# A change to a kernel

A Trainium2 kernel in raw Bass. Each change is traced through the code before it is run; then its result is given, and at the end why.

## The inputs

From the reference program:

~~~python
kernel_name = 'mk_macaron_d2_jaxref_r8_e247c4'
~~~

The reference program's inputs, by name, type and shape:

~~~text
L0_attn_x: float32 [4, 1024, 128]
L0_attn_router_w: float32 [128, 4]
L0_attn_in_w: float32 [4, 128, 772]
L0_attn_conv_w: float32 [4, 512, 4]
L0_attn_conv_b: float32 [4, 512]
L0_attn_dt_bias: float32 [4, 4]
L0_attn_A_log: float32 [4, 4]
L0_attn_D_skip: float32 [4, 4]
L0_attn_norm_w: float32 [4, 256]
L0_attn_out_w: float32 [4, 256, 128]
L0_ffn_w1s: float32 [128, 512]
L0_ffn_w2s: float32 [128, 512]
L0_ffn_w3s: float32 [512, 128]
L0_ffn_W1: float32 [8, 128, 512]
L0_ffn_W2: float32 [8, 128, 512]
L0_ffn_W3: float32 [8, 512, 128]
L0_ffn_Wg: float32 [128, 8]
L1_attn_w_q: float32 [16, 128]
L1_attn_b_q: float32 [16]
L1_attn_w_k: float32 [16, 128]
L1_attn_b_k: float32 [16]
L1_ffn_W1: float32 [8, 128, 512]
L1_ffn_b1: float32 [8, 512]
L1_ffn_W2: float32 [8, 512, 128]
L1_ffn_b2: float32 [8, 128]
L1_ffn_Wg: float32 [128, 8]
L1_ffn_bg: float32 [8]
~~~

## The kernel

This version passes the check below. Parts that the changes do not touch are left out, as marked.

~~~python
import numpy as np
import concourse.bass as bass
from concourse import mybir
from contextlib import ExitStack
F32 = mybir.dt.float32
BF16 = mybir.dt.bfloat16
I32 = mybir.dt.int32
U32 = mybir.dt.uint32
ALU = mybir.AluOpType
ACT = mybir.ActivationFunctionType
AX = mybir.AxisListType
ds = bass.ds
STAGES = ("ffn0", "mamba", "ffn0", "ffn1", "attn", "ffn1")
P = 128
D = 128
BATCH, SEQ = 4, 1024
TOK = BATCH * SEQ
NT = TOK // P
GRP = 4
NG = NT // GRP
# ... lines 21 to 27 left out
MEH = ME * MH
NM = ME + MEH
TAPS = 4
QK = 16
# ... lines 32 to 34 left out
        self.sem = ctx.enter_context(nc.semaphore(name))
# ... lines 36 to 41 left out
class Bench:
# ... lines 43 to 45 left out
    def sb(self, name, shape, dt=F32):
        return self.ctx.enter_context(self.nc.sbuf_tensor(name, shape, dt))
# ... lines 48 to 77 left out
def rounds(eng, n, lag, ring, step, fetch=None):
# ... lines 79 to 81 left out
    for t in range(lag):
        step(fixed(t), lambda behind: fetch(t, 1, behind)[0])
    with eng.Fori(0, full) as i:
        held = {}
        def ahead(q):
            def expert(behind):
                if behind not in held:
                    held[behind] = fetch(i * ring + lag, ring, behind)
# ... lines 90 to 94 left out
    for t in range(lag + full * ring, n + lag):
        step(fixed(t), lambda behind: fetch(t, 1, behind)[0])
def prepare(k, router, nr, loads, keep_rows):
    with ExitStack() as stack:
        back = k.scope(stack)("back", [P, NG, k.pending, GRP, D]) if k.pending else None
        normalised(k, back, router, nr, loads, keep_rows)
def normalised(k, back, router, nr, loads, keep_rows):
    nc = k.nc
    top, x, xn = k.pending, k.x, k.xn
# ... lines 104 to 107 left out
    transposed, xt_copied, routed, logits_kept = (
# ... lines 109 to 111 left out
    xnT, stat, mv, rstd = k.xnT, k.stat, k.mv, k.rstd
    rows = k.xn_rows.rearrange("(p t) d -> p t d", t=NT)
    ps_t, ps_r = k.ps[:, 0:2, :], k.ps[:, 2:4, :]
    k.start()
    with nc.Block() as block:
        @block.vector
        def _(dve):
            V = nc.vector
            def statistics(g):
                r = g % 2
                take_back(k, dve, g, top, back, returned)
                for j in range(GRP):
                    ins = V.bn_stats(stat[:, r, j, :], x[:, (g * GRP + j) * D:(g * GRP + j + 1) * D])
                ins.then_inc(own.sem, 1)
                dve.wait_ge(own.sem, own.at(g + 1))
                for j in range(GRP):
                    ins = V.bn_aggr(mv[:, r, j, :], stat[:, r, j, :])
                ins.then_inc(var_ready.sem, 1)
            def normalise(g):
                r = g % 2
                dve.wait_ge(rstd_ready.sem, rstd_ready.at(g + 1))
                for j in range(GRP):
                    t = g * GRP + j
                    ins = V.tensor_scalar(xn[:, t, :], x[:, t * D:(t + 1) * D],
                                          mv[:, r, j, 0:1], rstd[:, r, j:j + 1], ALU.subtract, ALU.mult)
                ins.then_inc(xn_ready.sem, 1)
            for g in range(NG + 1):
                if g < NG:
                    statistics(g)
# ... lines 141 to 153 left out
        def _(sp):
            bring_back(k, sp, top, back, returned)
            for dst, src in loads:
                sp.dma_start(dst, src, allow_slow_non_contiguous=True).then_inc(weights_in.sem, 16)
            if keep_rows:
                for g in range(NG):
                    sp.wait_ge(xn_ready.sem, xn_ready.at(g + 1))
                    sp.dma_start(rows[:, g * GRP:(g + 1) * GRP, :], xn[:, g * GRP:(g + 1) * GRP, :]).then_inc(stored.sem, 16)
# ... lines 162 to 164 left out
        def _(pe):
            def transpose(g):
                r = g % 2
                pe.wait_ge(xn_ready.sem, xn_ready.at(g + 1))
                pe.wait_ge(xt_copied.sem, xt_copied.at(g - 1))
                for j in range(GRP):
                    ins = nc.tensor.transpose(ps_t[:, r, j * P:(j + 1) * P], xn[:, g * GRP + j, :], k.ident[:, :])
                ins.then_inc(transposed.sem, 1)
            def score(g):
                r = g % 2
                pe.wait_ge(xt_copied.sem, xt_copied.at(g + 1))
                pe.wait_ge(logits_kept.sem, logits_kept.at(g - 1))
                for j in range(GRP):
                    ins = nc.tensor.matmul(ps_r[:, r, j * nr:(j + 1) * nr], xnT[:, (g * GRP + j) * P:(g * GRP + j + 1) * P],
                                           router, start=True, stop=True)
                ins.then_inc(routed.sem, 1)
            for g in range(NG + 1):
                if g < NG:
                    transpose(g)
                if g and nr:
                    score(g - 1)
        @block.scalar
        def _(act):
            def copy(g):
                act.wait_ge(transposed.sem, transposed.at(g + 1))
                nc.scalar.copy(xnT[:, g * GRP * P:(g + 1) * GRP * P], ps_t[:, g % 2, :]).then_inc(xt_copied.sem, 1)
            def keep(g):
                act.wait_ge(routed.sem, routed.at(g + 1))
                nc.scalar.copy(k.logits[:, g * GRP * nr:(g + 1) * GRP * nr], ps_r[:, g % 2, 0:GRP * nr]
                               ).then_inc(logits_kept.sem, 1)
            for g in range(NG + 1):
                if g < NG:
                    copy(g)
# ... lines 198 to 200 left out
    for s in (var_ready, rstd_ready, xn_ready, own, pool_own, transposed, xt_copied):
# ... lines 202 to 211 left out
def bring_back(k, sp, top, back, returned):
# ... lines 213 to 215 left out
    for g in range(NG):
        for c in range(top):
            sp.dma_start(back[:, g, c], kept[:, c, g * GRP:(g + 1) * GRP, :]).then_inc(returned[g].sem, 16)
def take_back(k, dve, g, top, back, returned):
# ... lines 220 to 223 left out
    if top == 1:
        xg = k.x[:, g * GRP * D:(g + 1) * GRP * D]
        V.scalar_tensor_tensor(xg, back[:, g, 0].rearrange("p j d -> p (j d)"), 0.5, xg,
# ... lines 227 to 229 left out
    for c in range(top):
        for j in range(GRP):
            t = g * GRP + j
            xt = k.x[:, t * D:(t + 1) * D]
            ins = V.scalar_tensor_tensor(xt, back[:, g, c, j, :], k.gate[:, c, t:t + 1], xt, ALU.mult, ALU.add)
# ... lines 235 to 269 left out
def route_positions(k, do, top):
    V, r4 = k.nc.vector, k.by_expert[4]
    NP = top * NT
    for c in range(top):
        cols = slice(c * NT, (c + 1) * NT)
        do(V.tensor_tensor(r4, k.by_expert[c], k.rt[3][:, :].rearrange("p (e t) -> p t e", e=NE), ALU.mult))
        do(V.tensor_reduce(k.posf[:, cols], r4, AX.X, ALU.add))
# ... lines 277 to 290 left out
def route(k, slots):
# ... lines 292 to 299 left out
    ps_rank, ps_cnt = k.ps[:, 0, 0:NE * NT], k.ps[:, 1, 0:NE * NT]
# ... lines 301 to 355 left out
def match_vector(k, dve, n, slots):
    V, r = k.nc.vector, n % 2
    cols = slice(n * GRP, (n + 1) * GRP)
    dve.wait_ge(k.lanes_put.sem, k.lanes_put.at(n - 1))
    dve.wait_ge(k.tiles_put.sem, k.tiles_put.at(n - 1))
    V.tensor_tensor(k.match[:, r, :, 0:slots], bcast(k.iota_bf[:, 0:slots], 1, GRP), bcast(k.hi[:, cols], 2, slots),
                    ALU.is_equal).then_inc(k.matched.sem, 1)
    dve.wait_ge(k.placed.sem, k.placed.at(n - 1))
    V.tensor_tensor(k.oh_lane[:, r, :, :], bcast(k.iota_bf[:, 0:P], 1, GRP), bcast(k.lo[:, cols], 2, P),
# ... lines 365 to 378 left out
def place_end(k, dve, batches, slots, top):
    V, table, own = k.nc.vector, k.ps[:, 6, 0:2 * slots], k.place_own
# ... lines 381 to 396 left out
def open_table(k, slots):
    k.nc.tensor.matmul(k.ps[:, 6, 0:2 * slots], k.ones_bf[:, :], k.zeros_bf[:, 0:2 * slots], start=True,
                       stop=False, skip_group_check=True)
def place_tensor(k, pe, n, slots):
# ... lines 401 to 403 left out
    for j in range(GRP):
        ins = k.nc.tensor.matmul(k.ps[:, 6, 0:2 * slots], k.oh_lane[:, n % 2, j, :], k.oh_slot[:, n % 2, j, 0:2 * slots],
                                 start=False, stop=False, skip_group_check=True)
    ins.then_inc(k.placed.sem, 1)
def shared(k, shared_loads, expert_loads, slots, early):
# ... lines 409 to 414 left out
    transposed, xt_copied, routed, logits_kept = (
# ... lines 416 to 421 left out
    h1, h2, py = k.ps[:, 0:2, :], k.ps[:, 2:4, :], k.ps[:, 4:6, :]
    ps_s, ps_t = k.ps[:, 6, 0:GRP * NE], k.ps[:, 7, :]
    ps_rank, ps_cnt = k.ps[:, 7, 0:NE * NT], k.ps[:, 7, NE * NT:2 * NE * NT]
    L3 = k.logits[:, 0:NT * NE].rearrange("p (t e) -> p t e", e=NE)
    stat, mv, rstd, x, xn, xnT = k.stat, k.mv, k.rstd, k.x, k.xn, k.xnT
    rows = k.xn_rows.rearrange("(p t) d -> p t d", t=NT)
# ... lines 428 to 432 left out
    with nc.Block() as block:
        @block.vector
        def _(dve):
            V = nc.vector
            do = Chain(dve, route_own)
            def statistics(g):
                r = g % 2
                for j in range(GRP):
                    ins = V.bn_stats(stat[:, r, j, :], x[:, (g * GRP + j) * D:(g * GRP + j + 1) * D])
                ins.then_inc(own.sem, 1)
                dve.wait_ge(own.sem, own.at(g + 1))
                for j in range(GRP):
                    ins = V.bn_aggr(mv[:, r, j, :], stat[:, r, j, :])
                ins.then_inc(var_ready.sem, 1)
            def normalise(g):
                r = g % 2
                dve.wait_ge(rstd_ready.sem, rstd_ready.at(g + 1))
                for j in range(GRP):
                    t = g * GRP + j
                    ins = V.tensor_scalar(xn[:, t, :], x[:, t * D:(t + 1) * D],
                                          mv[:, r, j, 0:1], rstd[:, r, j:j + 1], ALU.subtract, ALU.mult)
                ins.then_inc(xn_ready.sem, 1)
            def inner(u):
                g, b = divmod(u, FB)
# ... lines 457 to 461 left out
            def add(g):
                dve.wait_ge(down_done.sem, down_done.at(g + 1))
                xg = x[:, g * GRP * D:(g + 1) * GRP * D]
                V.scalar_tensor_tensor(xg, py[:, g % 2, :], 0.5, xg, ALU.mult, ALU.add).then_inc(added.sem, 1)
            statistics(0)
            statistics(1)
            normalise(0)
            for g in range(2, 5):
                statistics(g)
                normalise(g - 1)
            for u in range(NU):
# ... lines 473 to 475 left out
                if u in (1, 3):
                    statistics(u // 2 + 6)
                if u == 6:
                    normalise(7)
                if u == 0:
                    statistics(5)
# ... lines 482 to 523 left out
        def _(sp):
# ... lines 525 to 528 left out
            for g in range(NG):
                sp.wait_ge(xn_ready.sem, xn_ready.at(g + 1))
                sp.dma_start(rows[:, g * GRP:(g + 1) * GRP, :], xn[:, g * GRP:(g + 1) * GRP, :]).then_inc(stored.sem, 16)
# ... lines 532 to 534 left out
        def _(pe):
            def turn(g):
                pe.wait_ge(xn_ready.sem, xn_ready.at(g + 1))
                pe.wait_ge(xt_copied.sem, xt_copied.at(g))
                for j in range(GRP):
                    ins = nc.tensor.transpose(ps_t[:, j * P:(j + 1) * P], xn[:, g * GRP + j, :], k.ident[:, :])
                ins.then_inc(transposed.sem, 1)
            def score(g):
                pe.wait_ge(xt_copied.sem, xt_copied.at(g + 1))
                pe.wait_ge(logits_kept.sem, logits_kept.at(g))
                for j in range(GRP):
                    ins = nc.tensor.matmul(ps_s[:, j * NE:(j + 1) * NE], xnT[:, (g * GRP + j) * P:(g * GRP + j + 1) * P],
                                           k.wg0[:, :], start=True, stop=True)
                ins.then_inc(routed.sem, 1)
            def up_block(u):
                g, b = divmod(u, FB)
                if u == 0:
                    pe.wait_ge(shared_in.sem, shared_in.at(len(shared_loads)))
                if b == 0:
                    pe.wait_ge(xt_copied.sem, xt_copied.at(g + 1))
                pe.wait_ge(ready.sem, ready.at(u - 1))
                tokens = xnT[:, g * GRP * P:(g + 1) * GRP * P]
# ... lines 557 to 569 left out
            for u in range(NU):
# ... lines 571 to 573 left out
                if u in SCORE:
                    score(SCORE[u])
# ... lines 576 to 586 left out
        def _(act):
            def copy(g):
                act.wait_ge(transposed.sem, transposed.at(g + 1))
                nc.scalar.copy(xnT[:, g * GRP * P:(g + 1) * GRP * P], ps_t).then_inc(xt_copied.sem, 1)
            def keep(g):
                act.wait_ge(routed.sem, routed.at(g + 1))
                nc.scalar.copy(k.logits[:, g * GRP * NE:(g + 1) * GRP * NE], ps_s).then_inc(logits_kept.sem, 1)
            nc.scalar.activation(k.spare[:, 1:2], k.zero[:, 0:1], ACT.Gelu)
            copy(0)
            for u in range(NU):
# ... lines 597 to 599 left out
                if u in TURN:
                    copy(TURN[u])
# ... lines 602 to 607 left out
    for s in (var_ready, rstd_ready, xn_ready, own, pool_own, transposed, xt_copied, routed, logits_kept, stored):
# ... lines 609 to 617 left out
def experts(k, top, slots, early=0, by_token=False):
# ... lines 619 to 626 left out
    ps_t, py = k.ps[:, 0:2, 0:P], k.ps[:, 6:8, 0:D]
    h1, h2 = (k.ps[:, 2:4, :], k.ps[:, 4:6, :]) if top == 1 else (k.ps[:, 2:6, :], None)
# ... lines 629 to 633 left out
    def reader(engine):
        def fetch(t, count, behind):
            shift = behind % 4
            _, held = nc.values_load_multi_w_load_instructions(
                k.slot_expert[0:1, shift, ds(t - behind + shift, count)], engines=(engine,), min_val=0, max_val=NE - 1,
                skip_runtime_bounds_check_because="the table counts the experts whose first slot lies before a slot")
            return held
        return fetch
    k.start()
    with nc.Block() as block:
# ... lines 644 to 670 left out
        def _(pe):
            def turn(s, q, n):
                pe.wait_ge(gathered[q].sem, gathered[q].at(n + 1))
                pe.wait_ge(gT_ready.sem, gT_ready.at(s - 1))
                nc.tensor.transpose(ps_t[:, q % 2, :], k.rows_in[:, q, :], k.ident[:, :]).then_inc(transposed.sem, 1)
# ... lines 676 to 692 left out
            def down(s, q, n, e):
                pe.wait_ge(inner_ready.sem, inner_ready.at(s + 1))
                pe.wait_ge(y_ready.sem, y_ready.at(s - 1))
                for b in range(FB):
                    ins = nc.tensor.matmul(py[:, q % 2, :], k.inner_slot[:, q % RING, b * P:(b + 1) * P],
                                           w_dn[:, ds(e * (FB * D) + b * D, D)], start=(b == 0), stop=(b == FB - 1))
# ... lines 699 to 708 left out
        def _(act):
            def weights(s, q, n, e):
                act.wait_ge(up_done.sem, up_done.at(s - 1))
                nc.scalar.copy(k.w_slot[:, q % 2, :], w_up[:, ds(e * wide, wide)]).then_inc(weights_ready.sem, 1)
            def rows(s, q, n):
                act.wait_ge(transposed.sem, transposed.at(s + 1))
                act.wait_ge(up_done.sem, up_done.at(s - 1))
                nc.scalar.copy(k.gT[:, q % 2, :], ps_t[:, q % 2, :]).then_inc(gT_ready.sem, 1)
# ... lines 717 to 727 left out
            def step(at, expert):
                if at(0) and top == 2:
                    weights(*at(0), expert(0))
                if at(0):
                    rows(*at(0))
# ... lines 733 to 739 left out
        def _(dve):
# ... lines 741 to 749 left out
            def bias(s, q, n, e):
# ... lines 751 to 767 left out
            def output_biased(s, q, n, e):
# ... lines 769 to 771 left out
                V.tensor_tensor(k.y[:, q, :], py[:, q % 2, :], k.b2[:, ds(e * D, D)], ALU.add
                                ).then_inc(y_ready.sem, 1)
            def step(at, expert):
# ... lines 775 to 780 left out
                        output(*at(4))
                else:
                    if at(1):
                        bias(*at(1), expert(1))
                    if at(2):
                        silu(*at(2), expert(2))
                    if at(4):
                        output_biased(*at(4), expert(4))
            rounds(dve, slots, LEADS, RING, step, reader(mybir.EngineType.DVE))
    for s in (transposed, gT_ready, up_done, act_done, inner_ready, down_done, y_ready):
        s.close(slots)
    weights_ready.close(slots)
    if top == 2:
        biased.close(slots)
    for q in range(AHEAD):
        gathered[q].close((slots - q + AHEAD - 1) // AHEAD)
    for q in range(RING):
        stored[q].close((slots - q + RING - 1) // RING)
    k.pending = top
def attend(k, w):
# ... lines 801 to 807 stand in the diff
    w_turned, w_ready = k.counter("attn_w_turned"), k.counter("attn_w_ready")
    masks, zeros = k.counter("attn_masks"), k.counter("attn_zeros")
    projected, qk_ready = k.counter("attn_projected"), k.counter("attn_qk_ready")
    scored, summed, maxed, expd, turned, pt_ready, mixed, added = (
        k.counter(f"attn_{n}") for n in ("scored", "sum_inverted", "max_ready", "exp_done", "probs_turned",
                                        "probsT_ready", "mixed", "added"))
    own = k.counter("attn_vector_step")
    weights_in, bias_in = k.counter("weights_in", 16), k.counter("attn_bias_in", 16)
    stat_own, pool_own = k.counter("prep_vector_step"), k.counter("prep_pool_step")
    var_ready, rstd_ready, xn_ready, transposed, xt_copied = (
        k.counter(n) for n in ("prep_var_ready", "prep_rstd_ready", "prep_xn_ready", "prep_transposed", "prep_xt_copied"))
    back_counters(k)
    returned = [k.counter(f"attn_fetched{g}", 16, lead=0) for g in range(NG)]
    assert k.pending == 2
    k.pending = 0
    with ExitStack() as stack:
        S = k.scope(stack)
        back = S("back", [P, NG, 2, GRP, D])
        wqk, wT, bqk = S("wqk", [QK, 2, D]), S("wT", [P, 2, HALF]), S("bqk", [P, 2])
        qT, kT = S("qT", [P, TOK]), S("kT", [P, TOK])
        probs, pT = S("probs", [P, KEPT, SEQ]), S("pT", [P, 2, SEQ])
        keep, fill = S("keep", [P, P]), S("fill", [P, P])
        top, nmax, total, inv = S("top", [P, 2]), S("nmax", [P, 2]), S("total", [P, 8]), S("inv", [P, 2])
        shift = S("shift", [P, 2, GRP])
        x, xn, xnT, stat, mv, rstd = k.x, k.xn, k.xnT, k.stat, k.mv, k.rstd
        loads = [(wqk[:, 0, :], w["L1_attn_w_q"]), (wqk[:, 1, :], w["L1_attn_w_k"])]
# ... lines 834 to 851 stand in the diff
        k.start()
        with nc.Block() as block:
            @block.sync
            def _(sp):
                wait(sp, weights_in, len(loads))
                wait(sp, bias_in, len(biases))
            @block.gpsimd
            def _(pool):
                G = nc.gpsimd
                def deviations(g):
                    r = g % 2
                    wait(pool, var_ready, g + 1)
                    wait(pool, xn_ready, g - 1)
                    G.tensor_tensor(rstd[:, r, :], mv[:, r, :, 1], k.eps[:, 0:GRP], ALU.add).then_inc(pool_own.sem, 1)
                    wait(pool, pool_own, g * 3 + 1)
                    G.tensor_tensor(rstd[:, r, :], rstd[:, r, :], k.minus_half[:, 0:GRP], ALU.pow).then_inc(pool_own.sem, 1)
                    wait(pool, pool_own, g * 3 + 2)
                    G.tensor_tensor(shift[:, r, :], rstd[:, r, :], mv[:, r, :, 0], ALU.mult).then_inc(pool_own.sem, 1)
                    wait(pool, pool_own, g * 3 + 3)
                    G.tensor_scalar(shift[:, r, :], shift[:, r, :], -1.0, None, ALU.mult).then_inc(rstd_ready.sem, 1)
                def fetch(g, c):
                    for t in range(g * GRP, (g + 1) * GRP):
                        G.indirect_dma_start(back[:, g, c, t % GRP, :], None, k.y_rows[0:SLOTS2 * P, :],
                                             bass.IndirectOffsetOnAxis(ap=k.pos[:, c * NT + t:c * NT + t + 1], axis=0)
                                             ).then_inc(returned[g].sem, 16)
                G.memset(bqk[:, :], 0.0).then_inc(masks.sem, 1)
                fetch(0, 0)
                fetch(0, 1)
                G.affine_select(out=keep[:, :], in_=k.ones[:, :], compare_op=ALU.is_ge, fill=0.0, base=0,
                                pattern=[[-1, P]], channel_multiplier=1).then_inc(masks.sem, 1)
                wait(pool, masks, 2)
                G.tensor_scalar(fill[:, :], keep[:, :], -1.0, 10000.0 / SCALE, ALU.add, ALU.mult).then_inc(masks.sem, 1)
                fetch(1, 0)
                deviations(0)
                fetch(1, 1)
                fetch(2, 0)
                deviations(1)
                fetch(2, 1)
                for g in range(2, NG):
                    if g + 1 < NG:
                        fetch(g + 1, 0)
                        fetch(g + 1, 1)
                    deviations(g)
            @block.vector
            def _(dve):
                V = nc.vector
                def take(g, c):
                    if c == 0:
                        wait(dve, returned[g], 2 * GRP)
                    else:
                        wait(dve, k.first_added, g + 1)
                    for j in range(GRP):
                        t = g * GRP + j
                        xt = x[:, t * D:(t + 1) * D]
                        ins = V.scalar_tensor_tensor(xt, back[:, g, c, j, :], k.gate[:, c, t:t + 1], xt, ALU.mult, ALU.add)
                    ins.then_inc((k.added if c else k.first_added).sem, 1)
                def statistics(g):
                    r = g % 2
                    wait(dve, k.added, g + 1)
                    wait(dve, xn_ready, g - 1)
                    for j in range(GRP):
                        ins = V.bn_stats(stat[:, r, j, :], x[:, (g * GRP + j) * D:(g * GRP + j + 1) * D])
                    ins.then_inc(stat_own.sem, 1)
                    wait(dve, stat_own, g + 1)
                    for j in range(GRP):
                        ins = V.bn_aggr(mv[:, r, j, :], stat[:, r, j, :])
                    ins.then_inc(var_ready.sem, 1)
# ... lines 919 to 921 left out
                    last = ps_s[r][:, q * P:(q + 1) * P]
                    wait(dve, scored, n + 1)
                    if n == 0:
                        wait(dve, masks, 3)
                    V.tensor_tensor(last, last, keep[:, :], ALU.mult).then_inc(own.sem, 1)
                    wait(dve, own, n * 3 + 1)
                    V.tensor_tensor(last, last, fill[:, :], ALU.add).then_inc(own.sem, 1)
                    wait(dve, own, n * 3 + 2)
                    V.tensor_reduce(top[:, r:r + 1], ps_s[r][:, 0:(q + 1) * P], AX.X, ALU.max).then_inc(own.sem, 1)
                    wait(dve, own, n * 3 + 3)
                    wait(dve, expd, n - 1)
                    V.tensor_scalar(nmax[:, r:r + 1], top[:, r:r + 1], -SCALE, None, ALU.mult).then_inc(maxed.sem, 1)
                def add(n):
                    _, _, t = block_of(n)
                    r = n % 2
                    wait(dve, expd, n + 1)
                    V.reciprocal(inv[:, r:r + 1], total[:, n % 8:n % 8 + 1]).then_inc(summed.sem, 1)
                    wait(dve, mixed, n + 1)
                    wait(dve, summed, n + 1)
# ... lines 941 to 950 stand in the diff
                    if n < N:
                        maximum(n)
                        if group_behind(FIRST, n) is not None:
                            take(group_behind(FIRST, n), 0)
                        if group_behind(SECOND, n) is not None:
                            take(group_behind(SECOND, n), 1)
                        if group_behind(STATISTICS, n) is not None:
                            statistics(group_behind(STATISTICS, n))
                wait(dve, added, N)
            @block.tensor
# ... lines 961 to 978 stand in the diff
                    for c in range(0, (q + 1) * P, 512):
                        width = min(512, (q + 1) * P - c)
                        ins = nc.tensor.matmul(ps_s[n % 2][:, c:c + width], qT[:, t * P:(t + 1) * P],
                                               kT[:, b * SEQ + c:b * SEQ + c + width], start=True, stop=True)
                    ins.then_inc(scored.sem, 1)
                def turn(n):
                    _, q, _ = block_of(n)
                    wait(pe, expd, n + 1)
                    wait(pe, pt_ready, n)
                    for c in range(q + 1):
                        ins = nc.tensor.transpose(ps_t[:, c * P:(c + 1) * P], probs[:, n % KEPT, c * P:(c + 1) * P],
                                                  k.ident[:, :])
                    ins.then_inc(turned.sem, 1)
                def mix(n):
                    b, q, _ = block_of(n)
                    wait(pe, pt_ready, n + 1)
                    wait(pe, added, n)
                    for c in range(q + 1):
                        ins = nc.tensor.matmul(ps_o, pT[:, n % 2, c * P:(c + 1) * P], xn[:, b * QB + c, :],
                                               start=(c == 0), stop=(c == q))
# ... lines 999 to 1014 stand in the diff
                    if n >= MIX:
                        mix(n - MIX)
                    if n < N and group_behind(ROWS, n) is not None:
                        rows(group_behind(ROWS, n))
                    if n < N and group_behind(PROJECT, n) is not None:
                        project(group_behind(PROJECT, n))
            @block.scalar
            def _(act):
                A = nc.scalar
                def norm(g):
                    r = g % 2
                    wait(act, rstd_ready, g + 1)
                    for j in range(GRP):
                        t = g * GRP + j
                        ins = A.activation(xn[:, t, :], x[:, t * D:(t + 1) * D], ACT.Identity,
                                           scale=rstd[:, r, j:j + 1], bias=shift[:, r, j:j + 1])
# ... lines 1031 to 1043 stand in the diff
                    wait(act, maxed, n + 1)
                    wait(act, turned, n - KEPT + 1)
                    wait(act, added, n - 7)
                    A.activation(probs[:, n % KEPT, 0:width], ps_s[n % 2][:, 0:width], ACT.Exp, scale=SCALE,
                                 bias=nmax[:, n % 2:n % 2 + 1], accum_out=total[:, n % 8:n % 8 + 1]).then_inc(expd.sem, 1)
                def copy(n):
                    _, q, _ = block_of(n)
                    width = (q + 1) * P
                    wait(act, turned, n + 1)
                    wait(act, mixed, n - 1)
                    A.copy(pT[:, n % 2, 0:width], ps_t[:, 0:width]).then_inc(pt_ready.sem, 1)
                for dst, src in loads:
                    act.dma_start(dst, src).then_inc(weights_in.sem, 16)
                wait(act, masks, 1)
                for dst, src in biases:
                    act.dma_start(dst, src, allow_slow_non_contiguous=True).then_inc(bias_in.sem, 16)
                A.activation(wT[:, :, :], k.ones[:, :].rearrange("p (a n) -> p a n", a=2), ACT.Copy, scale=0.0
# ... lines 1061 to 1073 stand in the diff
                    if n < N:
                        exponential(n)
                        if group_behind(NORM, n) is not None:
                            norm(group_behind(NORM, n))
                        if group_behind(ROWS, n) is not None:
                            copy_rows(group_behind(ROWS, n))
                        if group_behind(PROJECT, n) is not None:
                            put(group_behind(PROJECT, n))
        weights_in.close(len(loads))
        bias_in.close(len(biases))
        for s in (scored, summed, maxed, expd, turned, pt_ready, mixed, added):
            s.close(N)
        own.close(3 * N)
        w_turned.close(1)
        w_ready.close(2)
        masks.close(3)
        zeros.close(1)
        for s in (projected, qk_ready, stat_own, var_ready, rstd_ready, xn_ready, transposed, xt_copied):
            s.close(NG)
# ... lines 1093 to 1097 left out
def mamba(k, w):
    nc = k.nc
    with ExitStack() as stack:
        S = k.scope(stack)
        m = Weights()
        m.win, m.wout, m.nw = S("win", [P, ME, ZW + CW + MH]), S("wout", [P, ME, 2, D]), S("nw", [P, ME * 2])
# ... lines 1104 to 1110 left out
        m.rows = S("rows", [P, NT * P], BF16)
# ... lines 1112 to 1128 left out
def mamba_units(k, m, S):
    nc = k.nc
    N = NT * MEH
    QUADS = 6 * MEH
    EARLY_PIECES = 6
    NJ = SEQ // P
    NP = BATCH * ME
# ... lines 1136 to 1138 left out
    PIECE = 13
# ... lines 1140 to 1160 left out
    ps_acs, ps_tot = k.ps[:, 4, :], k.ps[:, 5, :]
# ... lines 1162 to 1168 left out
    def piece(n):
        first = 2 if n in (1, 3) else 0
        return k.ps[:, first:first + 2, :].rearrange("p b n -> p (b n)")
    def piece_free(n):
        return n - 1 if n < EARLY_PIECES - 1 else n
    bankZ, bankX, bankL, bankY, bankS, bankYT = (k.ps[:, i, :] for i in range(2, 8))
    bankCB, bankO = bankX[:, 3 * P:4 * P], bankYT[:, ZW:ZW + D]
    heads = lambda t: t.rearrange("p (h d) -> p h d", h=MH)
    third = k.xn[:, :, :].rearrange("p (b j) d -> p b (j d)", b=NB)
# ... lines 1178 to 1181 left out
    def wait(eng, sig, n):
        if n > 0:
            eng.wait_ge(sig.sem, sig.at(n))
    def unit(u):
        pas, j = divmod(u, NJ)
        seq, e = divmod(pas, ME)
# ... lines 1188 to 1192 left out
    FIRST = 2 * EARLY_PIECES - PIECE
    steps = range(FIRST, NU + CLOSE + 1)
    ok = lambda u: 0 <= u < NU
    k.start()
    with nc.Block() as block:
        @block.tensor
        def _(pe):
            def project(n):
                pas, blk = divmod(n, NB)
                seq, e = divmod(pas, ME)
                wait(pe, a["conv"], piece_free(n))
                for half in range(2):
                    ins = nc.tensor.matmul(piece(n)[:, half * 512:(half + 1) * 512],
                                           m.win[:, e, ZW + blk * P:ZW + (blk + 1) * P],
                                           k.xnT[:, seq * SEQ + half * 512:seq * SEQ + (half + 1) * 512],
                                           start=True, stop=True)
                inc(ins, a["proj"])
            def z_unit(u):
                _, e, _, tile = unit(u)
                wait(pe, b["z_gate"], u)
                inc(nc.tensor.matmul(bankZ[:, 0:ZW], k.xnT[:, tile * P:(tile + 1) * P], m.win[:, e, 0:ZW],
                                     start=True, stop=True), b["z"])
            def open_unit(u):
                pas, e, j, tile = unit(u)
                cols = slice(j * P, (j + 1) * P)
# ... lines 1218 to 1221 left out
                inc(nc.tensor.matmul(bankCB, channels(pas, 2)[:, cols], channels(pas, 3)[:, cols], start=True, stop=True),
                    b["cb"])
                for blk in range(3):
                    ins = nc.tensor.transpose(bankX[:, blk * P:(blk + 1) * P], channels(pas, blk)[:, cols], k.ident[:, :])
                inc(ins, b["x_turned"])
                wait(pe, b["L"], u)
                rows = m.rows[:, tile * P:(tile + 1) * P]
                nc.tensor.matmul(bankL, rows, m.pickQ[:, e, :], start=True, stop=False, skip_group_check=True)
                for h in range(MH):
                    ins = nc.tensor.matmul(bankL[:, h * P:(h + 1) * P], m.pickA[:, e * MH + h, :], rows,
                                           start=False, stop=(h == MH - 1), skip_group_check=True)
                inc(ins, b["exponent"])
            def mix_unit(u):
                pas, e, j, _ = unit(u)
                r, cols = u % 2, slice(j * P, (j + 1) * P)
# ... lines 1237 to 1241 left out
                nc.tensor.matmul(bankY[:, ZW:2 * ZW], channels(pas, 3)[:, cols], state[:, e, :], start=True, stop=True)
                for h in range(MH):
                    hd = slice(h * HD, (h + 1) * HD)
                    if h % 2 == 0:
                        blk = h // 2
                        nc.tensor.matmul(bankY[:, blk * P:(blk + 1) * P], channels(pas, blk)[:, cols],
# ... lines 1248 to 1253 left out
            def turn_unit(u):
                wait(pe, b["y2"], u + 1)
                wait(pe, b["added"], u)
                for blk in range(2):
                    ins = nc.tensor.transpose(bankYT[:, blk * P:(blk + 1) * P], y2[:, u % 8, blk * P:(blk + 1) * P],
                                              k.ident[:, :])
# ... lines 1260 to 1272 left out
            def turn_rows():
                wait(pe, consts, 5)
                wait(pe, parts_ready, 1)
                for g in range(NG):
                    wait(pe, rows_copied, g - 1)
                    for j in range(GRP):
                        ins = nc.tensor.matmul(k.ps[:, 6 + g % 2, j * P:(j + 1) * P], parts[:, g * GRP + j, :],
                                               m.identb[:, :], start=True, stop=True)
                    ins.then_inc(rows_turned.sem, 1)
            project(0)
            project(1)
            project(2)
            sums()
            project(3)
            project(4)
            turn_rows()
            project(5)
            for u in range(FIRST + ZLEAD):
# ... lines 1291 to 1296 left out
            for t in steps:
# ... lines 1298 to 1307 left out
                if piece_of(t, 0) is not None:
                    project(piece_of(t, 0))
        @block.scalar
        def _(act):
            A = nc.scalar
            def begin(n):
# ... lines 1314 to 1317 left out
                inc(A.activation(cv[:, n % 2, :], piece(n), ACT.Identity, scale=m.cw[:, c, TAPS - 1:TAPS],
                                 bias=m.cb[:, c:c + 1]), a["started"])
            def tanh_piece(n):
                wait(act, a["conv"], n + 1)
                wait(act, a["silu"], n)
                inc(A.activation(th[:, :], cv[:, n % 2, :], ACT.Tanh), a["tanh"])
            def early_gate(n):
                tanh_piece(n)
                wait(act, a["tanh"], n + 1)
                inc(A.activation(th[:, :], th[:, :], ACT.Identity, bias=k.ones[:, 0:1]), a["sigmoid"])
            def z_unit(u):
                wait(act, b["z"], u + 1)
                wait(act, b["y2"], u - 7)
                inc(A.activation(sz[:, u % 8, :], bankZ[:, 0:ZW], ACT.Tanh, scale=0.5), b["z_tanh"])
            def open_unit(u):
# ... lines 1333 to 1335 left out
                inc(A.copy(XB[:, r, :], bankX[:, 0:ZW + P]), b["XB"])
                wait(act, b["exponent"], u + 1)
                wait(act, b["M"], u - 1)
                inc(A.activation(L[:, r, :], bankL, ACT.Exp), b["L"])
            def square(u):
# ... lines 1341 to 1343 left out
                inc(A.activation(sq[:, :], y2[:, u % 8, :], ACT.Square, scale=0.5 * float(ZW) ** -0.5,
                                 accum_out=ss[:, u // GRP % 2, u % GRP:u % GRP + 1]), b["squared"])
            def close_unit(u):
                wait(act, b["yT_turned"], u + 1)
                wait(act, b["out"], u - 1)
                inc(A.copy(yT[:, u % 2, :], bankYT[:, 0:ZW]), b["yT"])
            do = Chain(act, acted)
            wait(act, to_act, 1)
            do(A.activation(u_[:, :], av[:, :], ACT.Exp, scale=-1.0))
            do(A.activation(m.rout[:, :], m.rout[:, :], ACT.Exp))
            do(A.activation(m.aneg[:, :], m.aneg[:, :], ACT.Exp))
# ... lines 1355 to 1357 left out
            do(A.activation(dt[:, :], av[:, :], ACT.Ln))
            begin(1)
            wait(act, consts, 13)
            inc(A.copy(m.pickQ[:, :, :].rearrange("p e (h l) -> p (e h) l", h=MH), bcast(sel[:, 1, :], 2, P)), picked)
            wait(act, to_act, 3)
            do(A.activation(q[:, :], u_[:, :], ACT.Ln))
            early_gate(0)
            inc(A.copy(m.pickA[:, :, :], bcast(sel[:, 0, :], 2, P)), picked)
# ... lines 1366 to 1368 left out
            do(A.activation(m.wst[:, :], av[:, :], ACT.Exp))
            do(A.activation(m.ea[:, :], dt[:, :], ACT.Exp))
            do(A.activation(m.cd[:, :], ps_tot, ACT.Exp))
            early_gate(2)
            begin(3)
            for g in range(NG):
                wait(act, rows_turned, g + 1)
                A.copy(m.rows[:, g * GRP * P:(g + 1) * GRP * P], k.ps[:, 6 + g % 2, :]).then_inc(rows_copied.sem, 1)
            early_gate(3)
            begin(4)
            for e in range(ME):
                for b_ in range(2):
                    A.activation(m.wout[:, e, b_, :], m.wout[:, e, b_, :], ACT.Copy, scale=m.nw[:, e * 2 + b_:e * 2 + b_ + 1])
            for n in range(ME * 2):
                ins = A.activation(m.diagD[:, n, :], k.ident[:, :], ACT.Copy, scale=m.dsk[:, n:n + 1])
# ... lines 1384 to 1386 left out
            for u in range(FIRST + ZLEAD):
# ... lines 1388 to 1403 left out
        def _(dve):
            V = nc.vector
            def tap(n, i):
# ... lines 1407 to 1412 left out
                back = TAPS - 1 - i
                out = cv[:, n % 2, back:SEQ]
                inc(V.scalar_tensor_tensor(out, piece(n)[:, 0:SEQ - back], m.cw[:, c, i:i + 1], out, ALU.mult, ALU.add),
# ... lines 1416 to 1451 left out
            def add(u):
# ... lines 1453 to 1455 left out
                xt = k.x[:, tile * D:(tile + 1) * D]
# ... lines 1457 to 1500 left out
            for t in (m.ea, m.cd):
                first = t[:, :].rearrange("p (b c n) -> p b c n", b=BATCH, n=MEH)[:, :, 0, :]
# ... lines 1503 to 1513 left out
            for u in range(FIRST + ZLEAD):
# ... lines 1515 to 1541 left out
        def _(pool):
            G = nc.gpsimd
            def silu_piece(n):
                pas, blk = divmod(n, NB)
# ... lines 1546 to 1581 left out
            do(G.tensor_copy(m.identb[:, :], k.ident[:, :]))
# ... lines 1583 to 1628 left out
def setup(k, w):
# ... lines 1630 to 1633 left out
    k.x, k.xnT = S("x", [P, NT * D]), S("xnT", [P, TOK])
    k.xn = S("xn", [P, NT, D])
    k.stat, k.mv, k.rstd = S("stat", [P, 2, GRP, 6]), S("mv", [P, 2, GRP, 2]), S("rstd", [P, 2, GRP])
    k.logits = S("logits", [P, NT * NM])
    k.ident, k.ones, k.zero = S("ident", [P, P]), S("ones", [P, P]), S("zero", [P, 1])
    k.ones_bf, k.zeros_bf, k.before = S("ones_bf", [P, P], BF16), S("zeros_bf", [P, 2 * SLOTS2], BF16), S("before", [P, P], BF16)
# ... lines 1640 to 1655 left out
    k.ps = k.ctx.enter_context(nc.psum_tensor("ps", [P, 8, 512], F32))
    k.xn_rows = nc.dram_tensor("xn_rows", [TOK, D], F32, kind="Internal").ap()
    k.y_rows = nc.dram_tensor("y_rows", [2 * TOK + SLOTS2 * P, D], F32, kind="Internal").ap()
# ... lines 1659 to 1667 left out
    with nc.Block() as block:
# ... lines 1669 to 1674 left out
        def _(pool):
# ... lines 1676 to 1678 left out
            do(G.affine_select(out=k.ident[:, :], in_=k.ones[:, :], compare_op=ALU.is_equal, fill=0.0, base=0,
# ... lines 1680 to 1702 left out
def store(k, S, out):
# ... lines 1704 to 1706 left out
    back = S("back", [P, NG, top, GRP, D])
# ... lines 1708 to 1710 left out
    with nc.Block() as block:
        @block.vector
        def _(dve):
            for g in range(NG):
                take_back(k, dve, g, top, back, returned)
        @block.sync
        def _(sp):
            bring_back(k, sp, top, back, returned)
            for g in range(NG):
                sp.wait_ge(k.added.sem, k.added.at(g + 1))
                sp.dma_start(by_group[:, g], k.x[:, g * GRP * D:(g + 1) * GRP * D].rearrange("p (j d) -> p j d", j=GRP)
# ... lines 1722 to 1737 left out
def ffn0(k, w):
    with ExitStack() as stack:
        S = k.scope(stack)
        k.w12, k.w3 = S("w12", [P, NE + 1, 2 * FF]), S("w3", [P, NE + 1, FB, D])
        k.gl, k.inner = S("gl", [P, 2, GRP * P]), S("inner", [P, 2, FB, GRP * P])
        k.rows_in, k.gT, k.w_slot = S("rows_in", [P, 16, D]), S("gT", [P, 2, P]), S("w_slot", [P, 2, 2 * FF])
        k.inner_slot, k.y = S("inner_slot", [P, 4, FF]), S("y", [P, 4, D])
# ... lines 1745 to 1756 left out
def ffn1(k, w, by_token):
    nc = k.nc
    done = k.counter("router_biased")
    with ExitStack() as stack:
        S = k.scope(stack)
        k.w1, k.w2 = S("w1", [P, NE, FF]), S("w2", [P, NE, FB, D])
        k.b1, k.b2 = S("b1", [P, NE * FB]), S("b2", [P, NE * D])
        k.rows_in, k.gT, k.w_slot = S("rows_in", [P, 8, D]), S("gT", [P, 2, P]), S("w_slot", [P, 2, FF])
        k.inner_slot, k.hb, k.y = S("inner_slot", [P, 4, FF]), S("hb", [P, 4, FF]), S("y", [P, 4, D])
        loads = [
            (k.w1[:, :, :], w["L1_ffn_W1"].rearrange("e d f -> d e f")),
            (k.b2[:, :], w["L1_ffn_b2"].rearrange("e d -> (e d)").unsqueeze(0).to_broadcast([P, NE * D])),
# ... lines 1769 to 1788 left out
def kernel(**inputs):
# ... lines 1790 to 1799 left out
    out = nc.dram_tensor("out_x", (BATCH, SEQ, D), _mybir.dt.float32, kind="ExternalOutput").ap()
# ... lines 1801 to 1803 left out
~~~

## The check

Each version is built for the chip and then run in the instruction-level simulator with its race detector on. The run must end, and the outputs must be finite and agree with the reference within bounds. A version can fail by a data race, a semaphore race, a deadlock, NaN or inf, wrong values, a read of memory that it has not written, or a refusal by the build. The simulator fills memory that was never written with NaN and refuses most reads of bytes that still belong to an earlier tile.

## Change 1, to the kernel above

~~~diff
--- before.py
+++ after.py
@@ -801,7 +801,7 @@
     nc = k.nc
     QB = SEQ // P
     SCALE = float(QK) ** -0.5
-    ORDER = (3, 2, 7, 1, 6, 4, 5, 0)
+    ORDER, LAST = (3, 0, 2, 1, 7, 4, 6, 5), (3, 1, 2, 7, 6, 4, 5, 0)
     N = BATCH * QB
     TURN, MIX, KEPT = 2, 3, 4
     HALF = P // 2
@@ -834,18 +834,16 @@
         biases = [(bqk[0:QK, 0:1], w["L1_attn_b_q"].unsqueeze(1)), (bqk[0:QK, 1:2], w["L1_attn_b_k"].unsqueeze(1))]
         ps_s = [k.ps[:, 2 * r:2 * r + 2, :].rearrange("p b n -> p (b n)") for r in range(2)]
         ps_t = k.ps[:, 4:6, :].rearrange("p b n -> p (b n)")
-        ps_o = k.ps[:, 6, 0:D]
-        def ps_p(g):
-            return k.ps[:, 4 if g == 1 else 7, :]
+        ps_o, ps_p = k.ps[:, 6, 0:D], k.ps[:, 7, :]
         def block_of(n):
             b, i = divmod(n, QB)
-            return b, ORDER[i], b * QB + ORDER[i]
-        FIRST, SECOND = {0: 0, 1: 1}, {0: 0, 2: 1}
-        STATISTICS, NORM = {1: 0, 3: 1}, {2: 0, 5: 1}
-        ROWS, PROJECT = {3: 0, 6: 1}, {4: 0, 7: 1}
+            q = (LAST if b == BATCH - 1 else ORDER)[i]
+            return b, q, b * QB + q
+        FIRST, SECOND, STATISTICS, NORM, ROWS, PROJECT = (
+            {4 * g - (soon if g == 1 else back): g for g in range(1, NG)}
+            for soon, back in ((4, 7), (4, 6), (3, 5), (2, 4), (2, 3), (1, 2)))
         def group_behind(when, n):
-            b, i = divmod(n, QB)
-            return 2 * (b + 1) + when[i] if i in when and b + 1 < BATCH else None
+            return when.get(n)
         def wait(eng, signal, n):
             if n > 0:
                 eng.wait_ge(signal.sem, signal.at(n))
@@ -941,10 +939,9 @@
                     xt = x[:, t * D:(t + 1) * D]
                     V.scalar_tensor_tensor(xt, ps_o, inv[:, r:r + 1], xt, ALU.mult, ALU.add).then_inc(added.sem, 1)
                 V.memset(kT[HALF:, :], 0.0).then_inc(zeros.sem, 1)
-                for g in range(2):
-                    take(g, 0)
-                    take(g, 1)
-                    statistics(g)
+                take(0, 0)
+                take(0, 1)
+                statistics(0)
                 for n in range(N + MIX + 1):
                     if n > MIX:
                         add(n - MIX - 1)
@@ -961,18 +958,17 @@
             def _(pe):
                 def rows(g):
                     wait(pe, xn_ready, g + 1)
-                    if g > 1:
-                        wait(pe, qk_ready, g)
+                    wait(pe, qk_ready, g)
                     for j in range(GRP):
-                        ins = nc.tensor.transpose(ps_p(g)[:, j * P:(j + 1) * P], xn[:, g * GRP + j, :], k.ident[:, :])
+                        ins = nc.tensor.transpose(ps_p[:, j * P:(j + 1) * P], xn[:, g * GRP + j, :], k.ident[:, :])
                     ins.then_inc(transposed.sem, 1)
                 def project(g):
                     wait(pe, xt_copied, g + 1)
-                    nc.tensor.matmul(ps_p(g), wT[:, :, :].rearrange("p a n -> p (a n)"),
+                    nc.tensor.matmul(ps_p, wT[:, :, :].rearrange("p a n -> p (a n)"),
                                      xnT[:, g * GRP * P:(g + 1) * GRP * P], start=True, stop=True).then_inc(projected.sem, 1)
                 def score(n):
                     b, q, t = block_of(n)
-                    wait(pe, qk_ready, 2 * b + (1 if n % QB < 2 else 2))
+                    wait(pe, qk_ready, 2 * b + (1 if q < GRP else 2))
                     if n == 0:
                         wait(pe, zeros, 1)
                     wait(pe, expd, n - 1)
@@ -999,16 +995,13 @@
                     ins.then_inc(mixed.sem, 1)
                 wait(pe, weights_in, len(loads))
                 for i in range(2):
-                    ins = nc.tensor.transpose(ps_p(0)[:, i * QK:(i + 1) * QK], wqk[:, i, :], k.ident[0:QK, 0:QK])
+                    ins = nc.tensor.transpose(ps_p[:, i * QK:(i + 1) * QK], wqk[:, i, :], k.ident[0:QK, 0:QK])
                 ins.then_inc(w_turned.sem, 1)
                 wait(pe, w_ready, 2)
                 rows(0)
                 project(0)
-                rows(1)
-                score(0)
-                project(1)
                 for n in range(N + MIX):
-                    if 0 < n < N:
+                    if n < N:
                         score(n)
                     if 0 <= n - TURN < N:
                         turn(n - TURN)
@@ -1031,13 +1024,13 @@
                     ins.then_inc(xn_ready.sem, 1)
                 def copy_rows(g):
                     wait(act, transposed, g + 1)
-                    A.copy(xnT[:, g * GRP * P:(g + 1) * GRP * P], ps_p(g)).then_inc(xt_copied.sem, 1)
+                    A.copy(xnT[:, g * GRP * P:(g + 1) * GRP * P], ps_p).then_inc(xt_copied.sem, 1)
                 def put(g):
                     wait(act, projected, g + 1)
                     wait(act, bias_in, len(biases))
                     cols = slice(g * GRP * P, (g + 1) * GRP * P)
-                    A.activation(qT[:, cols], ps_p(g), ACT.Identity, bias=bqk[:, 0:1])
-                    A.activation(kT[0:HALF, cols], ps_p(g)[HALF:, :], ACT.Identity, bias=bqk[0:HALF, 1:2]).then_inc(qk_ready.sem, 1)
+                    A.activation(qT[:, cols], ps_p, ACT.Identity, bias=bqk[:, 0:1])
+                    A.activation(kT[0:HALF, cols], ps_p[HALF:, :], ACT.Identity, bias=bqk[0:HALF, 1:2]).then_inc(qk_ready.sem, 1)
                 def exponential(n):
                     _, q, _ = block_of(n)
                     width = (q + 1) * P
@@ -1061,13 +1054,10 @@
                              ).then_inc(w_ready.sem, 1)
                 wait(act, w_turned, 1)
                 wait(act, w_ready, 1)
-                A.copy(wT[:, :, 0:QK], ps_p(0)[:, 0:2 * QK].rearrange("p (a n) -> p a n", a=2)).then_inc(w_ready.sem, 1)
+                A.copy(wT[:, :, 0:QK], ps_p[:, 0:2 * QK].rearrange("p (a n) -> p a n", a=2)).then_inc(w_ready.sem, 1)
                 norm(0)
                 copy_rows(0)
-                norm(1)
                 put(0)
-                copy_rows(1)
-                put(1)
                 for n in range(N + TURN):
                     if n >= TURN:
                         copy(n - TURN)
~~~

### Trace

1. The diff, hunk by hunk.
 - Hunk 1: `ORDER` becomes (3,0,2,1,7,4,6,5), and a `LAST` order is added for the final batch.
 - Hunk 2: `ps_p` becomes PSUM bank 7 only, where group 1 used bank 4. `block_of` picks between the two orders. Six placement dicts are now keyed by absolute n for g = 1..7.
 - Hunk 3: of the group steps, the vector prologue keeps only `take(0,0)`, `take(0,1)`, `statistics(0)`. The group 1 part (counters `first_added`, `added`, `stat_own`, `var_ready`) leaves it.
 - Hunk 4: `rows` now waits on `qk_ready` for every g > 0. `score` waits by `q < GRP` instead of by position.
 - Hunk 5: the tensor prologue loses `rows(1)`, early `score(0)` and `project(1)`; the loop now scores n = 0.
 - Hunk 6: `copy_rows` and `put` read bank 7.
 - Hunk 7: the scalar prologue loses `norm(1)`, `copy_rows(1)`, `put(1)`.

2. Dict values, with NG = 8 and N = 32.
 - FIRST: {0:1, 1:2, 5:3, 9:4, 13:5, 17:6, 21:7}.
 - SECOND: {0:1, 2:2, 6:3, 10:4, 14:5, 18:6, 22:7}.
 - STATISTICS: {1:1, 3:2, 7:3, 11:4, ..., 23:7}.
 - NORM: {2:1, 4:2, 8:3, ..., 24:7}.
 - ROWS: {2:1, 5:2, 9:3, ..., 25:7}.
 - PROJECT: {3:1, 6:2, 10:3, ..., 26:7}.
 No dict has colliding keys, and each holds seven groups. The name `back` in the generator is local to it, so the SBUF tensor `back` used by `take` is untouched.

3. Does every score find its group projected earlier on the tensor queue? Batch 0, n = 0..3, has q = 3,0,2,1 and needs `qk_ready` 1. n = 4 has q = 7 and needs 2; `project(1)` is issued at n = 3. Middle: n = 12 (q = 7) needs group 3, projected at 10; n = 16 needs group 4, projected at 14. Last batch: n = 24,25,26 have q = 3,1,2 and need group 6, projected at 22. n = 27 has q = 7 and needs group 7, projected at 26. Causality keeps a block with q < 4 inside group 2b, both for `kT` columns and for `xn` chunks. This ordering holds.

4. Bank 7 reuse. The weight transposes write it, `A.copy(wT...)` reads it, and `wait(pe, w_ready, 2)` precedes `rows(0)`. `project(g)` waits on `xt_copied` g+1, `put` waits on `projected`, and `rows(g)` waits on `qk_ready` g. Every writer follows the previous reader by a completion wait. Banks 4 and 5 now belong only to `ps_t`, so the removal of bank 4 from `ps_p` takes a sharer away.

5. Does `add(n)` overwrite `x` before norm reads it? `add(n)` waits on `mixed` n+1, which descends from `score(n)`, whose `qk_ready` wait covers the tile's own group. `norm` of that group is therefore complete. No clash.

6. The vector engine waits on Pool's fetches, so the two queues go side by side. Pool, unchanged: `fetch(0,0)`, `fetch(0,1)`, masks, `fetch(1,0)`, `deviations(0)`, `fetch(1,1)`, `fetch(2,0)`, `deviations(1)`, `fetch(2,1)`, then for g = 2: `fetch(3,0)`, `fetch(3,1)`, `deviations(2)`.
 Vector: memset, `take(0,0)` (waits on `returned[0]` at 8 transfers, both fetched), `take(0,1)`, `statistics(0)`, which brings `var_ready` to 1. Pool's `deviations(0)` passes its `wait(pool, var_ready, 1)`, then issues `fetch(1,1)` and `fetch(2,0)` and enters `deviations(1)`.

7. `deviations(1)` begins with `wait(pool, var_ready, g + 1)`, which is `var_ready` 2. Only `statistics(1)` supplies the second increment. Pool's wait stands on its own in-order queue, so `fetch(2,1)` is not issued until it passes.

8. Vector loop, n = 0: `maximum(0)` needs `scored` 1. The scalar chain `norm(0)`, `copy_rows(0)`, `put(0)` and the tensor chain `rows(0)`, `project(0)`, `score(0)` supply it. Then `take(1,0)` waits on `returned[1]` at 8; `fetch(1,0)` and `fetch(1,1)` are both issued, so it passes. `take(1,1)` waits on `first_added` 2 and passes. STATISTICS has no key 0.

9. Vector loop, n = 1: `maximum(1)` needs `scored` 2, and `score(1)` needs only `qk_ready` 1 and no exponential, so it passes. The next test is `if group_behind(FIRST, n) is not None: take(group_behind(FIRST, n), 0)`, with FIRST[1] = 2, so `take(2, 0)` runs. It waits `wait(dve, returned[g], 2 * GRP)`, i.e. eight transfers of group 2.
 `fetch(2,0)` gives `returned[2]` four of them; the other four come from `fetch(2,1)`. That is behind `deviations(1)`, which is behind `var_ready` 2. `statistics(1)` is STATISTICS[1], the last item of the same vector step, after `take(2,0)`.

10. Is there another way out of this ring? `returned[2]` is incremented only by the printed `fetch`, and the sync block only waits for weights and biases. `var_ready` is incremented only by `statistics`. The `at` method is in left-out lines. The count of 8 equals the eight transfers of both fetches, and the same call passed for groups 0 and 1 only once both were issued. In the passing code `statistics(1)` stood in the prologue, ahead of the first `take(2, 0)`; hunk 3 removed it from there. The ring is closed: vector waits for Pool's `fetch(2,1)`, and Pool waits for vector's `statistics(1)`.

11. The rest, briefly. Scalar passes `exponential(0)` and `exponential(1)`, then stops at n = 2 on `maxed` 3, since `maximum(2)` comes after the stuck take. Tensor reaches n = 2 and stops at `rows(1)` on `xn_ready` 2, which needs `norm(1)`. Neither can release the ring.

12. Weighing. Bank use, score dependencies and `x` ordering close. The single fault is a circular wait at vector step n = 1, met on every schedule because both queues are in order and neither condition depends on timing. No earlier race appears in the printed lines. The forecast is a hang early in the attention stage, with vector stuck on `returned[2]` and Pool on `var_ready` 2.

Verdict before the run: it deadlocks (chance of passing: 3 in 100).

### Result

The version deadlocked.

~~~text
DeadlockException: Deadlock detected!
simulate(): machine quiescent with 31 timeline(s) still parked — deadlock:
  core 0 I-21524: parked on SemWait { wait: SyncWait { sync_type: semaphore, id: 112, ant_name: Some("prep_var_ready"), wait_mode: sem_ge_imm, wait_value: Some(38), wait_reg: None }, receive_overhead_ns: 35 }
  core 0 I-21768: parked on SemWait { wait: SyncWait { sync_type: semaphore, id: 240, ant_name: Some("attn_fetched2"), wait_mode: sem_ge_imm, wait_value: Some(128), wait_reg: None }, receive_overhead_ns: 7 }
[cut]
~~~

## Trying a fix

Steps 7 and 9 found it: `prep_var_ready` is Pool's wait in `deviations(1)`, and `attn_fetched2` at 128 = 8 × 16 is vector's in `take(2, 0)`. The rest is cut. Issuing `fetch(2, 1)` before `deviations(1)` breaks the ring and keeps the new placement.

~~~diff
--- before.py
+++ after.py
@@ -884,6 +884,6 @@
                 fetch(1, 1)
                 fetch(2, 0)
+                fetch(2, 1)
                 deviations(1)
-                fetch(2, 1)
                 for g in range(2, NG):
                     if g + 1 < NG:
~~~

All eight transfers of group 2 are now issued without `statistics(1)`, so `take(2, 0)` returns and `var_ready` 2 follows. Counts and buffers stay the same. For later groups `statistics(g)` stands at n = 4g - 5, before `take(g + 1, 0)` at 4g - 3, so the ring does not recur. Norm, rows and projection also precede their scores. A hidden fault in left-out lines is the remaining risk. Chance of passing: 92 in 100.

The patched version passed the check.

The run confirms that the swap ends the ring and that no later fault stops the program; the patched version was not run on a chip. The patch cures the fault and keeps the whole change. It gives up only the early place of `deviations(1)`, which now queues behind the issue of `fetch(2, 1)`. The code shows another place: calling `statistics` before the FIRST `take` in the vector step (not run).

## Why change 1 failed

The rule comes from the code: a wait may not stand ahead of the instruction that indirectly feeds it, when both are on the same in-order queue. The passing kernel had the same Pool order and the same wait in `take`; its prologue ran `statistics(1)` before the loop.

A chip would hang too (not run): the Trainium skill's page "Debugging Trainium Hangs" names unsatisfiable semaphore waits as a usual cause.

The trace in hindsight. Step 9 decided it: it set `take(2, 0)` and `statistics(1)` in the same vector step, in that order, and counted only four of the eight transfers of group 2 as issued. Steps 6 and 7 gave the Pool half of the ring. Step 10 noted that `at` is left out; the printed 128 fits a wait for all eight transfers. Steps 3 to 5, on score order, bank 7 and `x`, were tested only in part by the failing run, which stopped at n = 1 of the vector loop; the patched version keeps the single-bank `ps_p`, the two block orders and the placement table, and passes.

To carry over. When a wait or an increment changes place in its queue, as when a prologue step moves into a loop, merge the engines' queues around the waits concerned, including the order of calls inside one trip. Check that no wait stands ahead, on the same in-order queue, of the increment its producer needs first.
